# A change to a kernel

A Trainium2 kernel in raw Bass. Each change is traced through the code before it is run; then its result is given, and at the end why.

## The inputs

The reference program's inputs, by name, type and shape:

~~~text
x: float32 [32, 100, 256]
ctx_1024: float32 [32, 361, 256]
L0_attn_Wq_down: float32 [256, 1024]
L0_attn_Wk_down: float32 [256, 1024]
L0_attn_Wv_down: float32 [256, 1024]
L0_attn_Wq_up_c: float32 [64, 8]
L0_attn_Wq_up_e: float32 [64, 8]
L0_attn_Wk_up_c: float32 [64, 8]
L0_attn_Wk_up_e: float32 [64, 8]
L0_attn_Wv_up: float32 [64, 16]
L0_attn_Wc: float32 [256, 256]
L0_xattn_Wq: float32 [256, 256]
L0_xattn_bq: float32 [256]
L0_xattn_Wk: float32 [256, 256]
L0_xattn_bk: float32 [256]
L0_xattn_Wv: float32 [256, 256]
L0_xattn_bv: float32 [256]
L0_xattn_Wo: float32 [256, 256]
L0_xattn_bo: float32 [256]
L0_ffn_gate_w: float32 [64, 256]
L0_ffn_gate_b: float32 [64]
L0_ffn_w1: float32 [64, 176, 256]
L0_ffn_w2: float32 [64, 256, 176]
L0_ffn_w3: float32 [64, 176, 256]
L0_ffn_ws1: float32 [352, 256]
L0_ffn_ws2: float32 [256, 352]
L0_ffn_ws3: float32 [352, 256]
L1_attn_Wq: float32 [256, 256]
L1_attn_bq: float32 [256]
L1_attn_Wk: float32 [256, 256]
L1_attn_bk: float32 [256]
L1_attn_Wv: float32 [256, 256]
L1_attn_bv: float32 [256]
L1_attn_Wo: float32 [256, 256]
L1_attn_bo: float32 [256]
L1_xattn_Wqkv: float32 [768, 256]
L1_xattn_Wout: float32 [256, 256]
L1_xattn_b_out: float32 [256]
L1_xattn_Wgate: float32 [256, 256]
L1_xattn_b_gate: float32 [256]
L1_xattn_gamma: float32 [256]
L1_xattn_beta: float32 [256]
L1_ffn_norm1_w: float32 [256]
L1_ffn_w1: float32 [1024, 256]
L1_ffn_act_scale: float32 [1]
L1_ffn_act_bias: float32 [1]
L1_ffn_norm2_w: float32 [1024]
L1_ffn_w2: float32 [256, 1024]
~~~

## The kernel

This version passes the check below. Parts that the changes do not touch are left out, as marked.

~~~python
from contextlib import ExitStack
import numpy as np
import concourse.bass as bass
from concourse import mybir
F32 = mybir.dt.float32
F32R = mybir.dt.float32r
BF16 = mybir.dt.bfloat16
U32 = mybir.dt.uint32
ALU = mybir.AluOpType
ACT = mybir.ActivationFunctionType
AXIS_X = mybir.AxisListType.X
T = 100
D = 256
P = 128
KC = D // P
HEADS = 16
DH = D // HEADS
# ... lines 18 to 26 left out
    def before(i, u, j=0, steps=1):
# ... lines 28 to 51 left out
    def sb(self, name, shape, dt=F32):
        return self.ctx.enter_context(self.nc.sbuf_tensor(f"{self.stage}_{name}", shape, dt))
# ... lines 54 to 85 left out
        self.wo = self.keep("wo", [P, KC, D], w["L0_xattn_Wo"].rearrange(kp, p=P))
# ... lines 87 to 115 left out
        self.wo = self.keep("wo", [P, KC, D], w["L1_woT"].rearrange(kp, p=P))
# ... lines 117 to 194 left out
def self_attention(nc, NB, x_in, x_out, w, later_weights):
# ... lines 196 to 198 left out
    with ExitStack() as ctx:
# ... lines 200 to 227 left out
        yT = s.sb("yT", [P, KC, T])
# ... lines 229 to 254 left out
        y_turned, rec_ready, y_ready = s.sem("y_turned"), s.sem("rec_ready"), s.sem("y_ready")
        yT_turned, yT_ready, o_done, r_ready = (s.sem(n) for n in ("yT_turned", "yT_ready", "o_done", "r_ready"))
# ... lines 257 to 260 left out
        with nc.Block() as block:
            @block.sync
            def _(sp):
# ... lines 264 to 269 left out
                def residual(b):
                    k = b[1] % 2
                    sp.wait_ge(r_ready, at(b, 1, -1))
                    sp.dma_start(x_res[:, k, :], x_in[b[0] * 2 + b[1]]).then_inc(res_loaded[k], 16)
# ... lines 274 to 302 left out
            def _(pe):
# ... lines 304 to 347 left out
                def turn_kq(b, half, out_between):
# ... lines 349 to 355 left out
                    elif out_between:
                        pe.wait_ge(r_ready, at(later(b, -4), 1, 1))
# ... lines 358 to 401 left out
                def attend(b):
                    k = b[1] % 2
                    pe.wait_ge(exp_ready, at(b, 1, 1))
                    pe.wait_ge(v_ready, at(b, 1, 1))
                    pe.wait_ge(y_ready, at(later(b, -1), 1, 1))
                    for j in range(G):
                        for h in range(HPG):
                            o = (h * G + j) * T
                            last = nc.tensor.matmul(C[3][32 * h:32 * h + 32, j * T:(j + 1) * T], v1[:, k, 4 * j + h, :], prob[:, o:o + T],
                                                    start=True, stop=True)
                    last.then_inc(av_done, 1)
# ... lines 413 to 417 left out
                def turn_y(b, keys_between):
                    pe.wait_ge(y_ready, at(b, 1, 1))
                    if keys_between:
                        pe.wait_ge(kqT_ready, at(later(b, 3), 2, 2))
                    else:
                        pe.wait_ge(r_ready, at(later(b, -1), 1, 1))
                    for c in range(KC):
                        last = nc.tensor.transpose(C[2][:, c * T:(c + 1) * T], y[:, c * P:(c + 1) * P], ident[:T, :T])
                    last.then_inc(yT_turned, 1)
# ... lines 427 to 461 left out
            def _(act):
# ... lines 463 to 485 left out
                def y_out(b):
                    act.wait_ge(yT_turned, at(b, 1, 1))
                    act.wait_ge(o_done, at(later(b, -1), 1, 1))
                    nc.scalar.activation(yT[:].rearrange("p c t -> p (c t)"), C[2][:, 0:KC * T], ACT.Copy).then_inc(yT_ready, 1)
# ... lines 490 to 560 left out
            def _(dve):
# ... lines 562 to 565 left out
                for sem, per in ((roped, 1), (masked_ready, 1), (max_ready, 1), (rec_ready, 1), (y_ready, 1), (r_ready, 1), (o_stats_ready, 1), (o_mv_ready, 1),
# ... lines 567 to 585 left out
                def mask(b):
                    dve.wait_ge(scored, at(b, 1, 1))
                    dve.wait_ge(max_ready, at(later(b, -1), 1, 1))
                    nc.vector.tensor_tensor(masked[:].rearrange("p h (j t) -> p h j t", t=T), A[:T, :, 0:G * T].rearrange("p h (j t) -> p h j t", t=T),
                                            later_keys[:].unsqueeze(1).unsqueeze(1).to_broadcast([T, HPG, G, T]), ALU.add).then_inc(masked_ready, 1)
# ... lines 591 to 597 left out
                def divide(b):
                    dve.wait_ge(y_turned, at(b, 1, 1))
                    heads = C[3][:T, :].rearrange("p (h d) -> p h d", d=32)
                    nc.vector.reciprocal(rec[:].unsqueeze(2), heads[:, :, DH:DH + 1]).then_inc(rec_ready, 1)
                    dve.wait_ge(rec_ready, at(b, 1, 1))
                    dve.wait_ge(yT_turned, at(later(b, -1), 1, 1))
                    nc.vector.tensor_tensor(y[:].rearrange("p (h d) -> p h d", d=DH), heads[:, :, 0:DH],
                                            rec[:].unsqueeze(2).to_broadcast([T, HEADS, DH]), ALU.mult).then_inc(y_ready, 1)
                def add_residual(b):
# ... lines 607 to 610 left out
                    nc.vector.tensor_tensor(r[:], C[2][:T, 0:D], x_res[:, k, :], ALU.add).then_inc(r_ready, 1)
                    dve.wait_ge(r_ready, at(b, 1, 1))
# ... lines 613 to 638 left out
def cross_attention_strided(nc, NB, x_in, x_out, w, src_len, slot_rows, contrib, held):
# ... lines 640 to 649 left out
    with held.ctx:
# ... lines 651 to 654 left out
        wo = held.wo
# ... lines 656 to 662 left out
        x_bo = s.sb("x_bo", [T, 2, D])
# ... lines 664 to 673 left out
        yT = s.sb("yT", [P, KC, T])
# ... lines 675 to 695 left out
        p_turned, pT_ready, av_done, rec_ready, y_ready = (s.sem(n) for n in ("p_turned", "pT_ready", "av_done", "rec_ready", "y_ready"))
        y_turned, yT_ready, o_done, xbo_ready, r_ready = (s.sem(n) for n in ("y_turned", "yT_ready", "o_done", "xbo_ready", "r_ready"))
# ... lines 698 to 709 left out
        with nc.Block() as block:
# ... lines 711 to 756 left out
            def _(pe):
# ... lines 758 to 780 left out
                def queries(b):
# ... lines 782 to 820 left out
                def mix(b):
# ... lines 822 to 824 left out
                    pe.wait_ge(r_ready, at(later(b, -1), 1, 1))
# ... lines 826 to 828 left out
                def turn_y(b):
                    pe.wait_ge(y_ready, at(b, 1, 1))
                    for c in range(KC):
                        last = nc.tensor.transpose(AV[:, c * T:(c + 1) * T], y[:, c * P:(c + 1) * P], ident[:T, :T])
                    last.then_inc(y_turned, 1)
# ... lines 834 to 906 left out
            def _(pool):
# ... lines 908 to 915 left out
                def add_bias(b):
                    k = b[1] % 2
                    pool.wait_ge(res_loaded[k], loads_of(b, 1))
                    pool.wait_ge(r_ready, at(later(b, -2), 1, 1))
                    nc.gpsimd.tensor_tensor(x_bo[:, k, :], x_res[:, k, :], bo[:], ALU.add).then_inc(xbo_ready, 1)
# ... lines 921 to 932 left out
            def _(dve):
                for sem in (k_ready, first_max, max_ready, less_ready, pT_ready, rec_ready, y_ready, r_ready, stats_ready, mv_ready, var_ready,
# ... lines 935 to 952 left out
                def keys_out(b):
                    dve.wait_ge(k_done, at(b, 1, 1))
                    dve.wait_ge(scored, at(later(b, -1), 1, 1))
                    nc.vector.tensor_tensor(kT[:], KT[:, 0:KC * KPH].rearrange("p (g s) -> p g s", s=KPH),
                                            bk[:].unsqueeze(2).to_broadcast([P, KC, KPH]), ALU.add).then_inc(k_ready, 1)
# ... lines 958 to 966 left out
                def residual(b):
                    k = b[1] % 2
                    dve.wait_ge(o_done, at(b, 1, 1))
                    dve.wait_ge(xbo_ready, at(b, 1, 1))
                    dve.wait_ge(out_ready, at(later(b, -2), 1, 1))
                    nc.vector.tensor_tensor(r[:, k, :], AV[:T, D:2 * D], x_bo[:, k, :], ALU.add).then_inc(r_ready, 1)
                def moments(b):
                    k = b[1] % 2
                    dve.wait_ge(r_ready, at(b, 1, 1))
# ... lines 976 to 984 left out
                def divide(b):
                    dve.wait_ge(av_done, at(b, 1, 1))
                    dve.wait_ge(y_ready, at(b, 1, 0))
# ... lines 988 to 990 left out
                    nc.vector.tensor_tensor(y[:].rearrange("t (n two c) -> t n two c", two=2, c=HD), products()[:, :, :, 0:HD],
                                            rec[:].unsqueeze(3).to_broadcast([T, PAIRS, 2, HD]), ALU.mult).then_inc(y_ready, 1)
# ... lines 993 to 1020 left out
def route(nc, NB, x_in, w, slot_rows, xz, held, ffn):
    NT = NB * T // P
    M = FS // HC
    with held.ctx:
# ... lines 1025 to 1070 left out
        hot_ready, chosen_ready, counted, th_ready, h1_ready, hT_ready = (s.sem(n) for n in (
# ... lines 1072 to 1085 left out
        with nc.Block() as block:
# ... lines 1087 to 1172 left out
            def _(act):
                for sem in (xT_ready, e_ready, th_ready):
# ... lines 1175 to 1186 left out
                def gates(b):
# ... lines 1188 to 1190 left out
                    nc.scalar.activation(th[:], H1[k][:HC, :], ACT.Tanh, scale=0.5).then_inc(th_ready, 1)
# ... lines 1192 to 1217 left out
            def _(dve):
# ... lines 1219 to 1250 left out
                def mark(b):
# ... lines 1252 to 1254 left out
                    nc.vector.tensor_tensor(hot[:, k], expert_no[:].unsqueeze(1).to_broadcast([P, TOPK, EXPERTS]),
                                            top_i[:, k, 0:TOPK].unsqueeze(2).to_broadcast([P, TOPK, EXPERTS]), ALU.is_equal).then_inc(hot_ready, 1)
# ... lines 1257 to 1266 left out
                def gate_hidden(b):
                    k = b[1] % 2
                    dve.wait_ge(th_ready, at(b, 1, 1))
# ... lines 1270 to 1287 left out
                def pick(b, n):
# ... lines 1289 to 1295 left out
                    ins = nc.vector.tensor_tensor(picked[:, 1 - n], hot[:, k], what.unsqueeze(1).to_broadcast([P, TOPK, EXPERTS]), ALU.mult)
# ... lines 1297 to 1315 left out
                def body(b, has):
                    now, prev = has(0), has(-1)
                    if now:
                        invert(b)
                    if prev:
# ... lines 1321 to 1323 left out
                    if prev:
# ... lines 1325 to 1328 left out
                    if prev:
# ... lines 1330 to 1332 left out
                    if prev:
# ... lines 1334 to 1338 left out
                    if prev:
# ... lines 1340 to 1342 left out
                    if prev:
# ... lines 1344 to 1346 left out
                    if prev:
# ... lines 1348 to 1372 left out
def experts(nc, NB, w, slot_rows, contrib, held):
    with held.ctx:
        s, U = held.s, held.s.U
        done, before = counts(U)
# ... lines 1377 to 1396 left out
        xT_ready, th_ready, y_ready = s.sem("xT_ready"), s.sem("th_ready"), s.sem("y_ready")
# ... lines 1398 to 1400 left out
        with nc.Block() as block:
# ... lines 1402 to 1418 left out
            def _(pool):
                with pool.Fori(0, N) as i:
                    pool.wait_ge(places_known, done(i, U - 1))
                    pool.sem_inc(places_seen, 1)
                    for u in range(U):
                        pool.wait_ge(y_ready, done(i, u))
# ... lines 1425 to 1430 left out
            def _(pe):
# ... lines 1432 to 1434 left out
                with pe.Fori(0, EXPERTS // U) as i:
                    for u in range(U):
                        pe.wait_ge(x_loaded[u], 16 * i + 16)
                        pe.wait_ge(y_ready, before(i, u))
# ... lines 1439 to 1460 left out
            def _(act):
                for sem in (xT_ready, th_ready, y_ready):
                    act.sem_inc(sem, U)
                def body(i, first):
# ... lines 1465 to 1467 left out
                    for u in range(U):
                        act.wait_ge(up_done, done(i, u))
                        nc.scalar.activation(th[:, u, :], B[u][:, 0:FE], ACT.Tanh, scale=0.5).then_inc(th_ready, 1)
                    for u in range(U):
# ... lines 1472 to 1475 left out
                        nc.scalar.activation(y[:, u, :], B[u][:, 0:D], ACT.Copy, scale=sums[:, u, 0:1]).then_inc(y_ready, 1)
# ... lines 1477 to 1480 left out
            def _(dve):
# ... lines 1482 to 1487 left out
                def read_records(i):
                    for u in range(U):
                        dve.wait_ge(x_loaded[u], 16 * i + 16)
                    dve.wait_ge(y_ready, before(i, U - 1))
                    dve.wait_ge(expert_ready, i + 1)
                    nc.vector.tensor_tensor(mine[:], x_t[:, :, CHOICE:CHOICE + TOPK], expert[:].unsqueeze(2).to_broadcast([P, U, TOPK]),
# ... lines 1494 to 1497 left out
                    nc.vector.tensor_tensor(found[:, :, 1, :], mine[:], choice_no[:].unsqueeze(1).to_broadcast([P, U, TOPK]),
# ... lines 1499 to 1509 left out
                def body(i, first):
                    read_records(i)
                    for u in range(U):
                        dve.wait_ge(th_ready, done(i, u))
# ... lines 1514 to 1525 left out
def linear_attention(nc, NB, xz, contrib, x_out, held):
    EPS = 1e-6
    NU = NB // 2
    W2T = 2 * T
    HC8 = HEADS // KC
    LINES = 2 * GROUPS * HEADS
    with held.ctx:
# ... lines 1533 to 1535 left out
        wo = held.wo
# ... lines 1537 to 1548 left out
        x_bo = s.sb("x_bo", [T, 2, 2, D])
# ... lines 1550 to 1555 left out
        wt2 = s.sb("wt2", [P, KC, LINES])
# ... lines 1557 to 1559 left out
        clipped = s.sb("clipped", [LINES // 2, T])
        ecs = s.sb("ecs", [LINES // 2, T])
        esum = s.sb("esum", [LINES // 2, 1])
        rec = s.sb("rec", [LINES // 2, 1])
        shares = s.sb("shares", [P, T])
        v = s.sb("v", [T, 2, 2, D])
        kv = s.sb("kv", [P, 2, KC, P])
        g = s.sb("g", [T, 2, HEADS])
        y = s.sb("y", [T, 2, D])
        yT = s.sb("yT", [P, KC, W2T])
        r = s.sb("r", [T, 2, 2, D])
        x_o = s.sb("x_o", [T, 2, 2, D])
        spare = s.sb("spare", [T, 1])
        power = s.sb("power", [T, 4])
        ln_eps = s.sb("ln_eps", [T, 4])
# ... lines 1575 to 1582 left out
        X = [s.ps(f"X{k}", [P, 512]) for k in range(8)]
# ... lines 1584 to 1586 left out
        KEY, QUERY = 0, 1
        w_in = held.w_in
        power_set, half_set, wt_zero = (s.sem(n) for n in ("power_set", "half_set", "wt_zero"))
# ... lines 1590 to 1594 left out
        qk_done, th_ready, qk_ready, qke_ready = (s.sem(n) for n in ("qk_done", "th_ready", "qk_ready", "qke_ready"))
        v_done, v_ready, qk_turned, tok_ready = (s.sem(n) for n in ("v_done", "v_ready", "qk_turned", "tok_ready"))
# ... lines 1597 to 1601 left out
        kv_done, kv_ready, attended, g_ready, y_ready = (s.sem(n) for n in ("kv_done", "kv_ready", "attended", "g_ready", "y_ready"))
        y_turned, yT_ready, o_done, r_ready, out_ready = (s.sem(n) for n in ("y_turned", "yT_ready", "o_done", "r_ready", "out_ready"))
# ... lines 1604 to 1611 left out
        def wide(ap):
            return ap.rearrange("t two d -> t (two d)")
        def group(of, two):
            return slice(2 * HEADS * (2 * of + two), 2 * HEADS * (2 * of + two) + 2 * HEADS)
        def place(of, c):
            return 2 * c + (1 - of)
        def by_head(of):
            o = SHARES + of * (LINES // 2)
            return X[5][:T, o:o + LINES // 2].rearrange("t (two h) -> t two h", two=2)[:, :, 0:HEADS]
        with nc.Block() as block:
            @block.sync
            def _(sp):
# ... lines 1624 to 1649 left out
                periods(sp, NU, FIRST, LAST, REACH, body, 4)
                for k in range(2):
                    sp.wait_ge(stored[k], 16 * (NU // 2) + 16)
            @block.gpsimd
            def _(pool):
                for sem in (nmean_ready, var_ready, rstd_ready, shift_ready):
                    pool.sem_inc(sem, LEAD - 2)
# ... lines 1657 to 1663 stand in the diff
                nc.gpsimd.memset(power[:], -0.5).then_inc(power_set, 1)
                pool.wait_ge(power_set, 1)
                def add_halves(b, of):
                    k = b[1] % 2
# ... lines 1668 to 1693 left out
                def keep(b):
# ... lines 1695 to 1698 left out
                    pool.wait_ge(r_ready, at(later(b, -2), 1, 1))
                    nc.gpsimd.tensor_tensor(x_bo[:, k], x_3[:, k], bo[:].unsqueeze(1).to_broadcast([T, 2, D]), ALU.add).then_inc(kept, 1)
# ... lines 1701 to 1711 left out
                periods(pool, NU, FIRST, LAST, REACH, body, 4)
            @block.tensor
            def _(pe):
# ... lines 1715 to 1718 left out
                def turn_rows(b):
                    k = b[1] % 2
                    pe.wait_ge(x3_ready, at(b, 1, 1))
                    pe.wait_ge(tok_ready, at(later(b, -1), 2, 2))
                    for c in range(KC):
                        for two in range(2):
                            o = c * W2T + two * T
                            last = nc.tensor.transpose(X[0][:, o:o + T], x_3[:, k, two, c * P:(c + 1) * P], ident[:T, :T])
                    last.then_inc(x_turned, 1)
                def project(b, j):
                    half, of = divmod(j, 2)
                    o = of * D + half * P
# ... lines 1731 to 1738 stand in the diff
                    if j % 2:
                        last.then_inc(qk_done, 1)
                def values(b):
                    pe.wait_ge(v_ready, at(later(b, -1), 1, 1))
                    for two in range(2):
                        for c in range(KC):
                            last = nc.tensor.matmul(X[3][:T, two * D:(two + 1) * D], xT[:, c, two * T:(two + 1) * T], wv[:, c, :],
                                                    start=(c == 0), stop=(c == KC - 1))
                    last.then_inc(v_done, 1)
                def turn_qk(b, two):
                    k = b[1] % 2
# ... lines 1750 to 1755 stand in the diff
                            o = (1 - of) * D + c * P
                            last = nc.tensor.transpose(bank[:T, o:o + P], qk[:, k, place(of, c), two * T:(two + 1) * T], ident[:])
                    last.then_inc(qk_turned, 1)
                def against(b, column, weights, sums_of_other):
                    k = b[1] % 2
                    for c in range(KC):
                        for of in (KEY, QUERY):
                            for two in range(2):
                                columns = group(1 - of if sums_of_other else of, two)
                                last = nc.tensor.matmul(X[5][group(of, two), column:column + T], weights[:, c, columns],
                                                        qke[:, k, place(of, c), two * T:(two + 1) * T], start=(c == 0), stop=(c == KC - 1))
                    return last
                def denominators(b):
# ... lines 1769 to 1771 left out
                    pe.wait_ge(g_ready, at(later(b, -1), 1, 1))
                    against(b, DEN, wt1, False).then_inc(den_done, 1)
                def turn_inverse(b):
                    pe.wait_ge(inverted, at(b, 1, 1))
                    nc.tensor.transpose(X[5][:T, INV:INV + P], inv_h[:], ident[:]).then_inc(inv_turned, 1)
                def keys_values(b):
# ... lines 1778 to 1780 left out
                    for two in range(2):
                        for c in range(KC):
                            for h in range(GROUPS):
                                n, o = two * KC + c, c * P + 32 * h
                                last = nc.tensor.matmul(X[6][32 * h:32 * h + 32, 32 * n:32 * n + 32], tok[:, k, two, D + o:D + o + 32],
                                                        v[:, k, two, o:o + 32], start=True, stop=True)
                    last.then_inc(kv_done, 1)
                def weighted_sums(b):
                    k = b[1] % 2
                    pe.wait_ge(inv_ready, at(b, 1, 1))
                    pe.wait_ge(tok_ready, at(b, 2, 2))
                    for of in (KEY, QUERY):
                        for two in range(2):
                            last = nc.tensor.matmul(X[5][group(of, two), OWN:OWN + D], inv[:, k, group(of, two)],
                                                    tok[:, k, two, (1 - of) * D:(2 - of) * D], start=True, stop=True)
                    last.then_inc(own_done, 1)
                def turn_sums(b):
                    pe.wait_ge(own_ready, at(b, 1, 1))
                    for c in range(KC):
                        last = nc.tensor.transpose(X[5][:, TURNED + c * P:TURNED + (c + 1) * P], own_sums[:, c * P:(c + 1) * P], ident[:])
                    last.then_inc(own_turned, 1)
                def attend(b):
                    k = b[1] % 2
                    pe.wait_ge(kv_ready, at(b, 1, 1))
                    pe.wait_ge(y_ready, at(later(b, -1), 1, 1))
                    for two in range(2):
                        for c in range(KC):
                            n = two * KC + c
                            last = nc.tensor.matmul(X[7][:T, n * P:(n + 1) * P], qk[:, k, place(QUERY, c), two * T:(two + 1) * T], kv[:, two, c, :],
                                                    start=True, stop=True)
                    last.then_inc(attended, 1)
                def conserved(b):
                    pe.wait_ge(wt2_ready, at(b, 1, 1))
                    against(b, CONS, wt2, True).then_inc(cons_done, 1)
                def turn_shares(b):
                    pe.wait_ge(comp_ready, at(b, 1, 1))
                    pe.wait_ge(alloc_ready, at(b, 1, 1))
                    nc.tensor.transpose(X[5][:T, SHARES:SHARES + P], shares[:], ident[:]).then_inc(shares_turned, 1)
                def turn_y(b):
                    pe.wait_ge(y_ready, at(b, 1, 1))
                    for c in range(KC):
                        for two in range(2):
                            o = c * W2T + two * T
                            last = nc.tensor.transpose(X[6][:, o:o + T], y[:, two, c * P:(c + 1) * P], ident[:T, :T])
                    last.then_inc(y_turned, 1)
                def project_out(b, two):
# ... lines 1827 to 1836 stand in the diff
                def body(b, has):
                    now, prev, coming = has(0), has(-1), has(1)
                    if coming:
                        turn_rows(later(b, 1))
                    if now:
                        denominators(b)
                    if prev:
# ... lines 1844 to 1846 left out
                    if coming:
# ... lines 1848 to 1850 left out
                    if coming:
                        project(later(b, 1), 1)
                    if now:
                        turn_sums(b)
                    if coming:
                        project(later(b, 1), 2)
                    if now:
# ... lines 1858 to 1865 stand in the diff
                        turn_shares(b)
# ... lines 1867 to 1876 stand in the diff
            def _(act):
                for sem, per in ((x3_ready, 1), (xT_ready, 1), (th_ready, 2 * KC), (qk_ready, 1), (qke_ready, 1), (tok_ready, 2), (ecs_ready, 1),
                                 (yT_ready, 1), (out_ready, 1), (alloc_ready, 1), (inv_ready, 1), (wt2_ready, 1), (comp_ready, 1)):
                    act.sem_inc(sem, per * LEAD)
# ... lines 1881 to 1898 left out
                def rows_out(b):
                    act.wait_ge(x_turned, at(b, 1, 1))
                    act.wait_ge(v_done, at(later(b, -1), 1, 1))
                    nc.scalar.activation(xT[:].rearrange("p c t -> p (c t)"), X[0][:, 0:KC * W2T], ACT.Copy).then_inc(xT_ready, 1)
                def gates(b, half):
# ... lines 1904 to 1906 left out
                    for j in (2 * half, 2 * half + 1):
# ... lines 1908 to 1910 left out
                        nc.scalar.activation(th[:, j, :], X[1 + half][:, (j % 2) * W2T:(j % 2 + 1) * W2T], ACT.Tanh,
                                             scale=0.5, bias=b_half[:, n:n + 1]).then_inc(th_ready, 1)
                def gates_e(b):
                    k = b[1] % 2
                    act.wait_ge(th_ready, at(b, 2 * KC, 2 * KC))
# ... lines 1916 to 1921 left out
                def tokens_out(b, two):
# ... lines 1923 to 1926 left out
                    bank = X[0] if two else X[4]
                    nc.scalar.activation(tok[:, k, two, :], bank[:T, :], ACT.Copy).then_inc(tok_ready, 1)
                def inverse_out(b):
# ... lines 1930 to 1932 left out
                    act.wait_ge(g_ready, at(later(b, -2), 1, 1))
                    nc.scalar.activation(inv[:, k, :], X[5][:T, INV:INV + P], ACT.Copy).then_inc(inv_ready, 1)
                def sums_out(b):
                    act.wait_ge(own_turned, at(b, 1, 1))
                    act.wait_ge(cons_done, at(later(b, -1), 1, 1))
                    nc.scalar.activation(wt2[:].rearrange("p c n -> p (c n)"), X[5][:, TURNED:TURNED + KC * P], ACT.Copy).then_inc(wt2_ready, 1)
                def allocate(b):
# ... lines 1940 to 1943 left out
                    nc.scalar.activation(shares[LINES // 2:LINES, :], X[5][LINES // 2:LINES, CONS:CONS + T], ACT.Tanh, scale=0.5).then_inc(alloc_ready, 1)
                    act.wait_ge(rec_ready, at(b, 1, 1))
                    nc.scalar.activation(shares[0:LINES // 2, :], ecs[:], ACT.Copy, scale=rec[:]).then_inc(comp_ready, 1)
                def y_out(b):
                    act.wait_ge(y_turned, at(b, 1, 1))
                    act.wait_ge(o_done, at(later(b, -1), 1, 1))
                    nc.scalar.activation(yT[:].rearrange("p c t -> p (c t)"), X[6][:, 0:KC * W2T], ACT.Copy).then_inc(yT_ready, 1)
# ... lines 1951 to 1973 left out
                periods(act, NU, FIRST, LAST, REACH, body, 4)
            @block.vector
            def _(dve):
                for sem, per in ((v_ready, 1), (summed, 1), (sums_ready, 1), (wt1_ready, 1),
                                 (inverted, 1), (own_ready, 1), (clip_ready, 1), (rec_ready, 1), (vc_ready, 1),
                                 (kv_ready, 1), (g_ready, 1), (y_ready, 1), (r_ready, 1)):
# ... lines 1980 to 1984 left out
                def moments(b, has):
# ... lines 1986 to 1990 left out
                    if has(-3):
                        dve.wait_ge(r_ready, at(later(b, -3), 1, 1))
# ... lines 1993 to 2004 left out
                def invert(b):
                    dve.wait_ge(den_done, at(b, 1, 1))
                    dve.wait_ge(inv_turned, at(later(b, -1), 1, 1))
                    nc.vector.reciprocal(inv_h[:], X[5][:, DEN:DEN + T]).then_inc(inverted, 1)
                def mask_kv(b):
                    dve.wait_ge(kv_done, at(b, 1, 1))
                    dve.wait_ge(attended, at(later(b, -1), 1, 1))
                    own = X[6][:, 0:2 * KC * 32].rearrange("p (n d) -> p n d", d=32)
                    nc.vector.tensor_tensor(kv[:].rearrange("p two c (h d) -> p (two c) h d", d=32),
                                            own.unsqueeze(2).to_broadcast([P, 2 * KC, GROUPS, 32]),
                                            block_mask[:].rearrange("p (h d) -> p h d", d=32).unsqueeze(1).to_broadcast([P, 2 * KC, GROUPS, 32]),
                                            ALU.mult).then_inc(kv_ready, 1)
                def second_weights(b):
                    dve.wait_ge(own_done, at(b, 1, 1))
                    dve.wait_ge(own_turned, at(later(b, -1), 1, 1))
                    nc.vector.scalar_tensor_tensor(own_sums[:], X[5][:, OWN:OWN + D], EPS, own_dims[:], ALU.add, ALU.mult).then_inc(own_ready, 1)
                def first_weights(b):
                    k = b[1] % 2
                    sums = X[5][:, SUMS:SUMS + 4 * KC]
                    sums_e = X[5][:, SUMS_E:SUMS_E + 8 * KC]
# ... lines 2025 to 2029 left out
                    nc.vector.tensor_tensor(sums_e.rearrange("p (n two) -> p n two", two=2), sums.unsqueeze(2).to_broadcast([P, 4 * KC, 2]),
# ... lines 2031 to 2033 left out
                    for c in range(KC):
                        lines = wt1[:, c, :].rearrange("p (n h) -> p n h", h=HEADS)[:, :, HC8 * c:HC8 * (c + 1)]
                        last = nc.vector.tensor_tensor(lines, sums_e[:, 8 * c:8 * c + 8].unsqueeze(2).to_broadcast([P, 8, HC8]),
                                                       head_mask[:].unsqueeze(1).to_broadcast([P, 8, HC8]), ALU.mult)
                    last.then_inc(wt1_ready, 1)
                def gain(b):
                    k = b[1] % 2
                    dve.wait_ge(shares_turned, at(b, 1, 1))
                    dve.wait_ge(y_ready, at(later(b, -1), 1, 1))
                    queries = inv[:, k, LINES // 2:LINES].rearrange("t (two h) -> t two h", two=2)[:, :, 0:HEADS]
                    nc.vector.scalar_tensor_tensor(g[:], by_head(QUERY), 1.0, queries, ALU.add, ALU.mult).then_inc(g_ready, 1)
                def scale_out(b):
                    dve.wait_ge(attended, at(b, 1, 1))
                    dve.wait_ge(g_ready, at(b, 1, 1))
                    dve.wait_ge(y_turned, at(later(b, -1), 1, 1))
                    nc.vector.tensor_tensor(y[:].rearrange("t two (h d) -> t (two h) d", d=DH), X[7][:T, :].rearrange("t (n d) -> t n d", d=DH),
                                            wide(g[:]).unsqueeze(2).to_broadcast([T, 2 * HEADS, DH]), ALU.mult).then_inc(y_ready, 1)
                def clip(b):
                    dve.wait_ge(cons_done, at(b, 1, 1))
                    dve.wait_ge(ecs_ready, at(later(b, -1), 1, 1))
                    nc.vector.tensor_scalar(clipped[:], X[5][0:LINES // 2, CONS:CONS + T], -1.0, 1.0, ALU.max, ALU.min).then_inc(clip_ready, 1)
                def bias_values(b):
                    k = b[1] % 2
                    dve.wait_ge(v_done, at(b, 1, 1))
                    dve.wait_ge(kv_done, at(later(b, -2), 1, 1))
                    nc.vector.tensor_tensor(v[:, k], X[3][:T, :].rearrange("t (two d) -> t two d", two=2),
                                            bv[:].unsqueeze(1).to_broadcast([T, 2, D]), ALU.add).then_inc(v_ready, 1)
# ... lines 2061 to 2065 left out
                def weigh_values(b):
                    k = b[1] % 2
                    dve.wait_ge(shares_turned, at(b, 1, 1))
                    dve.wait_ge(v_ready, at(b, 1, 1))
                    heads = v[:, k].rearrange("t two (h d) -> t two h d", d=DH)
                    nc.vector.tensor_tensor(heads, heads, by_head(KEY).unsqueeze(3).to_broadcast([T, 2, HEADS, DH]), ALU.mult).then_inc(vc_ready, 1)
                def residual(b):
                    k = b[1] % 2
# ... lines 2074 to 2080 stand in the diff
                    if has(-1):
                        mask_kv(later(b, -1))
                    if has(0):
                        bias_values(b)
                        second_weights(b)
                    if has(2) or has(-3):
                        moments(b, has)
                    if has(0):
                        clip(b)
                    if has(2) or has(-3):
# ... lines 2091 to 2105 stand in the diff
                        nc.vector.tensor_reduce(six_sum[:], rows[:, 0, 1].rearrange("t e d -> t d e"), axis=AXIS_X, op=ALU.add).then_inc(second_summed, 1)
                        dve.wait_ge(second_summed, 1)
                        dve.wait_ge(xz_loaded[0], 16)
                        nc.vector.tensor_tensor(acc[:, 0, 1, :], acc[:, 0, 1, :], six_sum[:], ALU.add).then_inc(second_added, 1)
# ... lines 2110 to 2117 left out
                periods(dve, NU, FIRST, LAST, REACH, begin, 4)
def cross_attention(nc, NB, x_in, x_out, w, src_len, held):
# ... lines 2120 to 2128 left out
    with held.ctx:
# ... lines 2130 to 2151 left out
        kq = s.sb("kq", [ROWS, 2, LOTS, HEADS, 32])
        kqT = s.sb("kqT", [P, 2, G, WIDE])
        q2T = s.sb("q2T", [P, G, T])
        v1 = s.sb("v1", [ROWS, 2, NCH, HEADS, 32])
        prob = s.sb("prob", [ROWS, NCH, HEADS * T])
        oT = s.sb("oT", [P, G, T])
        rec = s.sb("rec", [T, HEADS])
        y = s.sb("y", [T, D])
        yT = s.sb("yT", [P, KC, T])
# ... lines 2161 to 2201 left out
        y_turned, rec_ready, y_ready = s.sem("y_turned"), s.sem("rec_ready"), s.sem("y_ready")
        yT_turned, yT_ready, o_done = s.sem("yT_turned"), s.sem("yT_ready"), s.sem("o_done")
        less_ready, dg_ready, th_ready, dif_ready, r_ready = (s.sem(n) for n in ("less_ready", "dg_ready", "th_ready", "dif_ready", "r_ready"))
# ... lines 2205 to 2210 left out
        with nc.Block() as block:
            @block.sync
            def _(sp):
# ... lines 2214 to 2223 left out
                def residual(b):
                    k = b[1] % 2
                    sp.wait_ge(less_ready, at(b, 1, -1))
                    sp.dma_start(x_res[:, k, :], x_in[b[0] * 2 + b[1]]).then_inc(res_loaded[k], 16)
# ... lines 2228 to 2233 left out
                def body(b, has):
                    if has(4):
                        rows(later(b, 4))
                    if has(0):
                        residual(b)
# ... lines 2239 to 2244 left out
            def _(pe):
# ... lines 2246 to 2351 left out
                def attend(b, n):
                    k = b[1] % 2
                    if n < NCH - 1:
                        pe.wait_ge(biased, at(b, NCH - 1, n + 1))
                    else:
                        pe.wait_ge(last_biased, at(b, 1, 1))
                    if n == 0:
                        pe.wait_ge(v_ready, at(b, 2, 2))
                        pe.wait_ge(oT_ready, at(later(b, -1), 1, 1))
                    rows = ROWS if n == NCH - 1 else STEP
                    for j in range(G):
                        for h in range(HPG):
                            o = (h * G + j) * T
                            last = nc.tensor.matmul(CA[32 * h:32 * h + 32, j * T:(j + 1) * T], v1[0:rows, k, n, 4 * j + h, :],
                                                    prob[0:rows, n, o:o + T], start=(n == 0 and j == 0), stop=(n == NCH - 1),
                                                    skip_group_check=True)
                    last.then_inc(av_done, 1)
# ... lines 2369 to 2377 left out
                def turn_y(b):
                    pe.wait_ge(y_ready, at(b, 1, 1))
                    for c in range(KC):
                        last = nc.tensor.transpose(C[2][:, c * T:(c + 1) * T], y[:, c * P:(c + 1) * P], ident[:T, :T])
                    last.then_inc(yT_turned, 1)
                def project_out(b):
                    pe.wait_ge(yT_ready, at(b, 1, 1))
                    for c in range(KC):
                        last = nc.tensor.matmul(C[2][:T, :], yT[:, c, :], wog[:, c, :], start=(c == 0), stop=(c == KC - 1))
# ... lines 2387 to 2435 left out
            def _(act):
# ... lines 2437 to 2480 left out
                def y_out(b):
                    act.wait_ge(yT_turned, at(b, 1, 1))
                    act.wait_ge(o_done, at(later(b, -1), 1, 1))
                    nc.scalar.activation(yT[:].rearrange("p c t -> p (c t)"), C[2][:, 0:KC * T], ACT.Copy).then_inc(yT_ready, 1)
                def gate(b):
                    act.wait_ge(dg_ready, at(b, 1, 1))
                    act.wait_ge(dif_ready, at(later(b, -1), 1, 1))
                    nc.scalar.activation(th[:], dg[:, D:2 * D], ACT.Tanh, scale=0.5).then_inc(th_ready, 1)
# ... lines 2489 to 2523 left out
            def _(pool):
# ... lines 2525 to 2557 left out
                def residual(b):
                    k = b[1] % 2
                    pool.wait_ge(res_loaded[k], loads_of(b, 1))
                    pool.wait_ge(r_ready, at(later(b, -2), 1, 1))
                    nc.gpsimd.tensor_tensor(less[:, k, 0:D], bo[:], x_res[:, k, :], ALU.subtract)
                    nc.gpsimd.tensor_tensor(twice[:, k, :], x_res[:, k, :], x_res[:, k, :], ALU.add).then_inc(less_ready, 1)
# ... lines 2564 to 2579 left out
            def _(dve):
# ... lines 2581 to 2586 left out
                nc.vector.tensor_copy(bo_wide[:], bo_col[:].unsqueeze(2).to_broadcast([P, KC, T])).then_inc(wide_ready, 1)
# ... lines 2588 to 2628 left out
                def divide(b):
                    dve.wait_ge(y_turned, at(b, 1, 1))
                    heads = C[2][:T, :].rearrange("p (h d) -> p h d", d=32)
                    nc.vector.reciprocal(rec[:].unsqueeze(2), heads[:, :, DH:DH + 1]).then_inc(rec_ready, 1)
                    dve.wait_ge(rec_ready, at(b, 1, 1))
                    dve.wait_ge(yT_turned, at(later(b, -1), 1, 1))
                    nc.vector.tensor_tensor(y[:].rearrange("p (h d) -> p h d", d=DH), heads[:, :, 0:DH],
                                            rec[:].unsqueeze(2).to_broadcast([T, HEADS, DH]), ALU.mult).then_inc(y_ready, 1)
                def differ(b):
# ... lines 2638 to 2640 left out
                    dve.wait_ge(th_ready, at(later(b, -1), 1, 1))
                    dve.wait_ge(dif_ready, at(later(b, -1), 1, 1))
                    nc.vector.tensor_tensor(dg[:], C[2][:T, :], less[:, k, :], ALU.add).then_inc(dg_ready, 1)
                def mix(b):
                    k = b[1] % 2
                    dve.wait_ge(th_ready, at(b, 1, 1))
                    nc.vector.scalar_tensor_tensor(dif[:], th[:], 1.0, dg[:, 0:D], ALU.add, ALU.mult).then_inc(dif_ready, 1)
                    dve.wait_ge(dif_ready, at(b, 1, 1))
                    nc.vector.scalar_tensor_tensor(r[:], dif[:], 0.5, twice[:, k, :], ALU.mult, ALU.add).then_inc(r_ready, 1)
                    dve.wait_ge(r_ready, at(b, 1, 1))
# ... lines 2651 to 2699 left out
def bit_ffn(nc, NB, x_in, x_out, held):
# ... lines 2701 to 2705 left out
    with held.ctx:
# ... lines 2707 to 2757 left out
        r_ready, o_stats_ready, o_mv_ready, o_var_ready, o_rstd_ready, out_ready = (s.sem(n) for n in (
# ... lines 2759 to 2764 left out
        with nc.Block() as block:
            @block.sync
            def _(sp):
# ... lines 2768 to 2773 left out
                def residual(b):
                    k = b[1] % 2
                    sp.wait_ge(r_ready, at(b, 1, -1))
                    sp.dma_start(x_res[:, k, :], x_tiles[b[0] * 2 + b[1]]).then_inc(res_loaded[k], 16)
# ... lines 2778 to 2793 left out
            def _(pool):
# ... lines 2795 to 2801 left out
                def weigh(b, has):
# ... lines 2803 to 2807 left out
                    if has(-2):
                        pool.wait_ge(r_ready, at(later(b, -2), 1, 1))
# ... lines 2810 to 2842 left out
            def _(pe):
# ... lines 2844 to 2867 left out
                def down(b):
                    k = b[1] % 2
                    pe.wait_ge(hiT_ready, at(b, 1, 1))
                    pe.wait_ge(r_ready, at(later(b, -2), 1, 1))
# ... lines 2872 to 2941 left out
            def _(dve):
                for sem in (xn_ready, hn_ready, x_max, h_max, x_scaled, h_scaled, xi_ready, hi_ready, r_ready, o_stats_ready, o_mv_ready, out_ready):
# ... lines 2944 to 2995 left out
                def residual(b, slot):
                    k = b[1] % 2
                    dve.wait_ge(y_done, at(b, 1, 1))
                    dve.wait_ge(res_loaded[k], loads_of(b, 1))
                    dve.wait_ge(backw_ready, at(b, 1, 1))
                    dve.wait_ge(out_ready, at(b, 1, 0))
                    nc.vector.scalar_tensor_tensor(r[:], Y[k][:, 0:D], backw[:, slot, 0:1], x_res[:, k, :], ALU.mult, ALU.add).then_inc(r_ready, 1)
                def moments(b):
                    dve.wait_ge(r_ready, at(b, 1, 1))
# ... lines 3005 to 3037 left out
def at(b, per, nth):
    i, off = b
    return i * (2 * per) + ((off + LEAD) * per + nth)
def later(b, d):
    return (b[0], b[1] + d)
# ... lines 3043 to 3045 left out
def periods(eng, NB, first, last, reach, body, lo=2):
# ... lines 3047 to 3057 left out
def decoder(nc, x, out, w):
    NB = x.shape[0]
# ... lines 3060 to 3182 left out
~~~

## The check

Each version is built for the chip and then run in the instruction-level simulator with its race detector on. The run must end, and the outputs must be finite and agree with the reference within bounds. A version can fail by a data race, a semaphore race, a deadlock, NaN or inf, wrong values, a read of memory that it has not written, or a refusal by the build. The simulator fills memory that was never written with NaN and refuses most reads of bytes that still belong to an earlier tile. The race detector takes semaphore waits and drains, with what follows from them, as order. Queue order serves between TensorE's matmuls and transposes, except in the row-tile case below; on another engine it does not order a compute instruction's write after an earlier compute instruction's read, whatever the distance. It also counts as data races, when nothing orders them, two engines on one PSUM bank and 32-partition quadrant, reads included; two matmuls from different row tiles of one tiling mode into one bank and quadrant; and two Pool instructions in which different Q7 cores both read or both write the same 16 partitions, the cores being counted from each operand's start partition. A wait on an engine's compute instruction covers its earlier compute instructions. Most reads of SBUF or PSUM bytes last written under another tensor's name are refused, padding included.

## Change 1, to the kernel above

~~~diff
--- before.py
+++ after.py
@@ -1657,7 +1657,6 @@
                 for sem in (halved, sixth_ready, third_ready, added, kept):
                     pool.sem_inc(sem, LEAD)
                 nc.gpsimd.memset(wt1[:], 0.0).then_inc(wt_zero, 1)
-                nc.gpsimd.memset(wt2[:], 0.0).then_inc(wt_zero, 1)
                 nc.gpsimd.memset(minus[:], -1.0)
                 nc.gpsimd.memset(ln_eps[:], LN_EPS)
                 nc.gpsimd.memset(flow_eps[:], EPS)
@@ -1731,8 +1730,6 @@
                     if j == 0:
                         pe.wait_ge(xT_ready, at(b, 1, 1))
                         pe.wait_ge(th_ready, at(later(b, -1), 2 * KC, 2 * KC))
-                    if j == 2:
-                        pe.wait_ge(r_ready, at(later(b, -4), 1, 1))
                     for c in range(KC):
                         last = nc.tensor.matmul(X[1 + half][:, of * W2T:(of + 1) * W2T], wqk[:, c, o:o + P], xT[:, c, :],
                                                 start=(c == 0), stop=(c == KC - 1))
@@ -1750,6 +1747,7 @@
                     if two == 0:
                         pe.wait_ge(qk_ready, at(b, 1, 1))
                         pe.wait_ge(tok_ready, at(later(b, -1), 2, 1))
+                        pe.wait_ge(r_ready, at(later(b, -3), 1, 1))
                     bank = X[0] if two else X[4]
                     for of in (QUERY, KEY):
                         for c in range(KC):
@@ -1827,10 +1825,10 @@
                     if two == 0:
                         pe.wait_ge(yT_ready, at(b, 1, 1))
                         pe.wait_ge(r_ready, at(later(b, -1), 1, 1))
-                        if b[1] + 3 < NU:
-                            pe.wait_ge(th_ready, at(later(b, 3), 2 * KC, 2 * KC))
+                        if b[1] + 2 < NU:
+                            pe.wait_ge(tok_ready, at(later(b, 2), 2, 1))
                     for c in range(KC):
-                        last = nc.tensor.matmul(X[2][:T, two * D:(two + 1) * D], yT[:, c, two * T:(two + 1) * T], wo[:, c, :],
+                        last = nc.tensor.matmul(X[4][:T, two * D:(two + 1) * D], yT[:, c, two * T:(two + 1) * T], wo[:, c, :],
                                                 start=(c == 0), stop=(c == KC - 1))
                     if two == 1:
                         last.then_inc(o_done, 1)
@@ -1858,8 +1856,6 @@
                         conserved(b)
                     if coming:
                         project(later(b, 1), 3)
-                    if prev:
-                        attend(later(b, -1))
                     if has(-2):
                         project_out(later(b, -2), 0)
                     if now:
@@ -1867,10 +1863,13 @@
                     if has(-2):
                         project_out(later(b, -2), 1)
                     if prev:
-                        turn_y(later(b, -1))
+                        attend(later(b, -1))
                     if coming:
                         turn_qk(later(b, 1), 0)
                         turn_qk(later(b, 1), 1)
+                    if prev:
+                        turn_y(later(b, -1))
+                    if coming:
                         values(later(b, 1))
                 periods(pe, NU, FIRST, LAST, REACH, body, 4)
             @block.scalar
@@ -2074,7 +2073,7 @@
                     dve.wait_ge(o_done, at(b, 1, 1))
                     dve.wait_ge(kept, at(b, 1, 1))
                     dve.wait_ge(out_ready, at(later(b, -2), 1, 1))
-                    nc.vector.tensor_tensor(r[:, k], X[2][:T, :].rearrange("t (two d) -> t two d", two=2), x_bo[:, k], ALU.add).then_inc(r_ready, 1)
+                    nc.vector.tensor_tensor(r[:, k], X[4][:T, :].rearrange("t (two d) -> t two d", two=2), x_bo[:, k], ALU.add).then_inc(r_ready, 1)
                 def body(b, has):
                     if has(0):
                         invert(b)
@@ -2091,15 +2090,14 @@
                         aggregate(b, has)
                     if has(0):
                         compete(b)
+                        weigh_values(b)
+                        gain(b)
+                    if has(-2):
+                        residual(later(b, -2))
                     if has(-1):
                         scale_out(later(b, -1))
-                    if has(0):
-                        weigh_values(b)
-                        gain(b)
                     if has(1):
                         first_weights(later(b, 1))
-                    if has(-2):
-                        residual(later(b, -2))
                 def begin(b, has):
                     if b[1] == FIRST:
                         dve.wait_ge(rows_loaded[0], 16)
~~~

### Trace

1. Hunks in order.
 - Pool setup: the memset of `wt2` goes, and one increment of `wt_zero` with it.
 - `project`: the `j == 2` wait on `r_ready` of unit b-4 goes (bank `X[2]`).
 - `turn_qk`: gains a wait on `r_ready` of unit b-3 before writing `X[4]`.
 - `project_out`: the guard changes from `th_ready` of b+3 to `tok_ready` of b+2 (2, 1), and the output moves from `X[2]` to `X[4]`.
 - PE body: `attend(b-1)` moves after `project_out(b-2, 1)`, and `turn_y(b-1)` moves after both `turn_qk` calls.
 - DVE `residual`: reads `X[4]` in place of `X[2]`.
 - DVE body: `weigh_values(b)`, `gain(b)` and `residual(b-2)` now come before `scale_out(b-1)`. Before, the order was `scale_out(b-1)`, `weigh_values(b)`, `gain(b)`, `first_weights(b+1)`, `residual(b-2)`.

2. Is the `wt2` memset needed for its values? `sums_out` writes `wt2[:].rearrange("p c n -> p (c n)")` from `X[5][:, TURNED:TURNED + KC * P]`, which is 256 columns. `wt2` is `[P, KC, LINES]`, and `shares` of 128 partitions is split at `LINES // 2` with `shares[LINES // 2:LINES, :]`, so LINES is 128 and the whole buffer is 256 columns. The only printed reader is `conserved`, behind `wt2_ready`. Every byte is written before the read, so the values do not need the memset.

3. Who waits on `wt_zero`? No wait on it is printed. If a left-out line asks for 2, it can no longer be met; if it asks for 1, nothing changes. The deciding line is left out, so this place stays open.

4. Bank `X[2]` without the `j == 2` wait. That wait kept `project(b, 2)` from overwriting the projection that `residual` of b-4 read. Both the `project_out` write and the `residual` read have left the bank. The `th_ready` guard in `project_out`, which protected the gate reads of `X[2]`, also has no subject there now. Reuse by gates is covered at `j == 0` by `th_ready` of the previous unit at (2*KC, 2*KC). The removal is consistent.

5. Bank `X[4]`, first direction: can `project_out` overwrite transposed tokens that ACT is still reading? In body b, the PE calls `project_out(b-2, 0)`. The last `turn_qk` was for unit b, in body b-1. Its half 0 goes to `X[4]`, and ACT reads it in `tokens_out(b, 0)`, the first `tok_ready` of unit b. The guard is `tok_ready, at(later(b, 2), 2, 1)` with p = b-2, hence that very increment. At the tail, p = NU-2 and NU-1 skip the wait. The last `turn_qk` is for NU-1 in body NU-2, and `project_out(NU-3)` in body NU-1 waited for its copy, so queue order on the PE carries that forward.

6. Second direction: `turn_qk(b+1, 0)` in body b must follow `residual(b-2)`, which reads `X[4]`. Its wait is on `later(b+1, -3)` = b-2, and `residual` increments `r_ready` on that read. Half 1 goes to `X[0]`. `project_out(b-2)` itself waits on `r_ready` of b-3. The output slice `X[4][:T, two * 256 : ...]` fits 512 fp32 columns of one bank, and the two halves are closed groups one after the other. The bank hand-over is ordered.

7. PE order against DVE order. `turn_qk(b+1, 0)` now needs `residual(b-2)` of the same body. `residual(b-2)` needs `o_done`, given by `project_out(b-2, 1)`, earlier in the PE body. `attend(b-1)` needs `kv_ready` of b-1, from `mask_kv` early in the DVE body, and `y_ready` of b-2, from the previous body. No cycle arises from these alone. The DVE must still reach `residual(b-2)`, which sits behind `gain(b)`.

8. Can `gain(b)` get through at its new place? Its lines are `dve.wait_ge(shares_turned, at(b, 1, 1))` and `dve.wait_ge(y_ready, at(later(b, -1), 1, 1))`. The first is met by `turn_shares(b)`, which the PE reaches before `attend`. The second asks for `y_ready` of unit b-1. The producer is `scale_out`, which ends in `.then_inc(y_ready, 1)`. Unit b-1 is scaled by `scale_out(later(b, -1))` in the same DVE body, and in the new order that call comes after `gain(b)`.

9. Numbers, to see whether the initial credit hides it. `at` gives `i * 2 + (off + LEAD) + nth` for per = 1. `y_ready` appears in the DVE's list with per 1. The `sem_inc` under it is left out, but `turn_y(b)` waits for `y_ready` at off + LEAD + 1 as proof of unit b's write, which fits a start of LEAD, as in ACT's `act.sem_inc(sem, per * LEAD)`.
 - Unit 0: `gain(0)` asks for (-1 + LEAD) + 1 = LEAD, which the credit meets. No `scale_out` is due before it.
 - Unit 1: `gain(1)` asks for (0 + LEAD) + 1 = LEAD + 1. Only `scale_out(0)` raises the value to that, and it is behind `gain(1)` on the same queue.
 - A middle unit would ask for one more than the earlier bodies supply, in the same way.
 A larger credit would make `turn_y(b)` pass before y is written, so it cannot be the escape.

10. Could any other engine add to `y_ready` in this stage? ACT's and Pool's printed initial lists lack it, and the semaphore's only printed increment is in `scale_out`. The wait is also no leftover: `g` is one buffer `[T, 2, HEADS]`, `scale_out(b-1)` reads g of b-1, and `gain(b)` overwrites it. The DVE therefore stops in body 1. `residual` and `first_weights(2)` never issue, and the PE runs up to `turn_y(0)`, which waits for the same `y_ready` value of LEAD + 1.

11. `weigh_values(b)`, moved with it, waits on `shares_turned` and `v_ready` of b, neither of which depends on `scale_out(b-1)`. Moving `turn_y(b-1)` on the PE is harmless to `yT`, since `y_out` follows `y_turned`.

12. Weighing. The bank moves are guarded in both directions, and the `wt_zero` count is open, though a failure there would also be a hang. The certain fault on every schedule is the DVE waiting in `gain(1)` for `y_ready` at LEAD + 1, a value produced only by its own later instruction. It stalls before any output of this stage is complete. The forecast is a deadlock.

Verdict before the run: it deadlocks (chance of passing: 3 in 100).

### Result

The version deadlocked.

~~~text
DeadlockException: Deadlock detected!
simulate(): machine quiescent with 30 timeline(s) still parked — deadlock:
  Core 0: DVE waits for an instruction of its own.
  The program has branches, so an instruction said to be still to come may never run.
  Core 0: DVE is stuck at I-7816 (TensorScalarPtr, kernel.py:2043): la_y_ready (Sem160) is 4 and must be >= 5. DVE I-7820 (TensorTensor, kernel.py:2048) would add 1, but comes
~~~

## Trying a fix

Steps 8 to 10 found it. The stuck I-7816 (line 2043) is `gain(1)`: `la_y_ready` is 4, the credit, and must be 5. I-7820 (line 2048) is `scale_out(0)`, queued behind it; the message is cut there. `gain(b)` must again follow `scale_out(b-1)`.

~~~diff
--- before.py
+++ after.py
@@ -2092,9 +2092,10 @@
                         compete(b)
                         weigh_values(b)
-                        gain(b)
                     if has(-2):
                         residual(later(b, -2))
                     if has(-1):
                         scale_out(later(b, -1))
+                    if has(0):
+                        gain(b)
                     if has(1):
                         first_weights(later(b, 1))
~~~

`scale_out(b-1)` now supplies `y_ready` before `gain(b)` asks for it. It needs `attend(b-1)` and the previous unit's `g_ready` and `y_turned`, none behind this `gain`. `residual(b-2)` stays early, needing only `project_out(b-2, 1)`, so `turn_qk` can proceed. Reaching `gain(1)` suggests that the lower `wt_zero` count already suffices. The remaining risk is a left-out wait or reader of bank `X[4]`, or an order that `r_ready` formerly carried; a pass is likely. Chance of passing: 83 in 100.

The patched version passed the check.

The run confirms that the circular wait is gone and that the remaining bank moves agree with the check; the patched version was not run on a chip. The patch cures the fault. It gives up the early place of `gain(b)`. "Must again follow" is too strong: a second slot of `g`, with the wait one unit further back, would also serve. "Needing only `project_out(b-2, 1)`" is false: `residual` also waits on `kept` and `out_ready`. "The previous unit's `g_ready` and `y_turned`" is wrong too: `scale_out(b-1)` waits on `g_ready` of b-1 and `y_turned` of b-2. The `wt_zero` remark rested on left-out lines.

## Why change 1 failed

An engine runs its stream in order, so an unmet wait whose only producer is a later instruction of that stream never ends. In the kernel before change 1, `scale_out(b-1)` came first, so the wait that protects the single buffer `g` had its producer ahead of it in the queue.

A chip would hang too (not run): the Trainium skill's page "Debugging Trainium Hangs" lists an unsatisfiable set of semaphore waits as a cause, and VectorE's queue is strict FIFO.

The trace in hindsight. The forecast of a deadlock was right. Step 8 decided it by following the wait in `gain` to its only producer, and step 9 showed that the credit covers unit 0 alone. Step 9 inferred that credit because the `sem_inc` under the DVE list is left out; the message bears it out. Step 3 stayed open on `wt_zero`. The patched version still lacks the `wt2` memset and its increment and runs to the end, so no wait there needs the second count. The bank hand-over of steps 5 and 6 stands unchanged in the patched version, so its order holds in the simulator.

To carry over. When calls are reordered within one engine's loop body, look up the producer of every wait in the moved call. If the count that it asks for comes only from a later instruction of the same engine, or from another engine that first waits for such an instruction, that instruction has to come ahead of the wait, or, in the second case, the other engine's increment ahead of its own wait. Where the wait only guards a buffer, it can instead reach back a further unit, with another slot for the buffer.
